# A change to a kernel

A Trainium2 kernel in raw Bass. Each change is traced through the code before it is run; then its result is given, and at the end why.

## The inputs

The reference program's inputs, by name, type and shape:

~~~text
x: float32 [8, 128, 512]
itok_B_3_7: int32 [8]
itok_Bx16_0_63: int32 [8, 16]
itok_B_207_1644: int32 [8]
L0_cond_weight: float32 [8, 512, 512]
L0_attn_wq: float32 [512, 512]
L0_attn_wk: float32 [512, 128]
L0_attn_wv: float32 [512, 128]
L0_attn_wo: float32 [512, 512]
L0_cond2_Wq: float32 [4096, 512]
L0_cond2_Wk: float32 [1024, 512]
L0_cond2_Wv: float32 [1024, 512]
L0_cond2_Wo: float32 [512, 4096]
L0_cond2_q_norm_w: float32 [128]
L0_cond2_k_norm_w: float32 [128]
L0_cond2_k_cache: float32 [64, 32, 8, 128]
L0_cond2_v_cache: float32 [64, 32, 8, 128]
L0_ffn_gate: float32 [8, 16]
L0_ffn_kernel: float32 [512, 512]
L0_ffn_bias: float32 [512]
L0_ffn_lora_A: float32 [16, 32, 512]
L0_ffn_lora_B: float32 [16, 512, 32]
L0_ffn_lora_A_shared: float32 [32, 512]
L0_ffn_lora_B_shared: float32 [512, 32]
~~~

## The kernel

This version passes the check below. Parts that the changes do not touch are left out, as marked.

~~~python
from contextlib import ExitStack
import numpy as np
import concourse.bass as bass
from concourse import mybir
F32 = mybir.dt.float32
R32 = mybir.dt.float32r
BF16 = mybir.dt.bfloat16
I32 = mybir.dt.int32
ALU = mybir.AluOpType
ACT = mybir.ActivationFunctionType
AX = mybir.AxisListType
P = 128
B = 8
D = 512
C = D // P
H1, KV1, HD1 = 32, 8, 16
R1 = H1 // KV1
QKV1 = (H1 + 2 * KV1) * HD1
SCALE1 = HD1 ** -0.5
STEPS = B * KV1
H2, KV2, HD2 = 32, 8, 128
R2 = H2 // KV2
PAGES, PAGE, PAGES_ROW = 64, 32, 16
CACHED = PAGE * PAGES_ROW
KEYS = CACHED + P
KC = KEYS // P
SCALE2 = 1.0 / float(np.sqrt(HD2))
EPS = 1e-6
QC = R2 * HD2
WC = QC + 2 * HD2
GROUPS = KV2 * B
HALF = HD2 // 2
N_LORA, RANK = 16, 32
GJ = 8
LFLAT = D * RANK // GJ
MASKED = -1e30
LOWEST = -3e38
MAGIC_ROUND = 12582912.0
TWO_PI_PARTS = (6.28125, 0.0019350051879882812, 3.019916050561733e-07)
PI_SAFE = 3.1415925
RSQRT_MAGIC = 0x5F3759DF
def build_program(nc, I, out):
    ctx = ExitStack()
    with ctx:
        def sb(name, shape, dt=F32, scope=ctx):
            return scope.enter_context(nc.sbuf_tensor(name, shape, dt))
        def sem(name):
            return ctx.enter_context(nc.semaphore(name))
        x1_dram = nc.dram_tensor("x1_dram", [B, P, D], F32, kind="Internal").ap()
        tabs_dram = nc.dram_tensor("tabs_dram", [B, P, 4 * HD2], F32, kind="Internal").ap()
        aeff_dram = nc.dram_tensor("aeff_dram", [GJ, B, LFLAT], F32, kind="Internal").ap()
        beff_dram = nc.dram_tensor("beff_dram", [GJ, B, LFLAT], F32, kind="Internal").ap()
        bank = [ctx.enter_context(nc.psum_tensor(f"bank{i}", [P, 512], F32)) for i in range(4, 8)]
        pair = [ctx.enter_context(nc.psum_tensor(f"pair{i}", [P, 2, 512], F32)) for i in range(2)]
        b0, b1, b2, b3 = (pair[0][:, 0, :], pair[0][:, 1, :], pair[1][:, 0, :], pair[1][:, 1, :])
        b4, b5, b6, b7 = (t[:, :] for t in bank)
        xT_h = sb("xT_h", [P, C, B * P], R32)
        xT_l = sb("xT_l", [P, C, B * P], R32)
# ... lines 59 to 67 left out
        lw_raw = s1("lw_raw", [P, C, D])
        lw_h, lw_l = s1("lw_h", [P, C, D], R32), s1("lw_l", [P, C, D], R32)
        wa_h, wa_l = s1("wa_h", [P, C, QKV1], R32), s1("wa_l", [P, C, QKV1], R32)
        wo_h, wo_l = s1("wo_h", [P, C, D], R32), s1("wo_l", [P, C, D], R32)
        xr = [s1(f"xr{k}", [P, C, P]) for k in range(2)]
# ... lines 73 to 78 left out
        causal = s1("causal", [P, P])
        ids = s1("ids", [1, B], I32)
        lens_i = s1("lens_i", [P, B], I32)
        pos = s1("pos", [P, B])
        tok_no = s1("tok_no", [P, 1])
        inv_freq = s1("inv_freq", [P, HALF])
        qw, kw = s1("qw", [P, HD2]), s1("kw", [P, HD2])
        gate_bd = s1("gate_bd", [P, GJ * B])
        acc_flat = acc2[:, :, :].rearrange("p b d -> p (b d)")
        AN = B * HALF
# ... lines 89 to 91 left out
        LH = LFLAT // 2
        la = kv[0][:, :, :].rearrange("p c n -> p (c n)")
        leff = kv[1][0:GJ * B, :, :].rearrange("p c n -> p (c n)")
        raw = ExitStack()
        w_raw, wo_raw = sb("w_raw", [P, C, QKV1], F32, raw), sb("wo_raw", [P, C, D], F32, raw)
        raw.close()
        qT = [s1(f"qT{k}", [P, H1 // 2, P], R32) for k in range(2)]
        kT = [s1(f"kT{k}", [P, KV1 // 2, P], R32) for k in range(2)]
# ... lines 100 to 156 left out
        def ev(name):
            if name not in sems:
                sems[name] = sem(name)
            return sems[name]
        counted = {}
        def after(eng, ins, name, n=1):
            counted[name] = counted.get(name, 0) + n
            ins.then_inc(ev(name), n)
            eng.wait_ge(ev(name), counted[name])
        def wait(eng, name, n):
            if n >= 1:
                eng.wait_ge(ev(name), n)
        def f32(ap):
            return ap.bitcast(F32)
        def split_mm(pe, o, pairs, part=0, parts=1):
            size = len(pairs) // parts
            for n in range(size * part, size * (part + 1)):
                ah, al, bh, bl = pairs[n]
                pe.matmul(o, ah, bh, start=(n == 0), stop=False)
                pe.matmul(o, ah, bl, start=False, stop=False)
                last = pe.matmul(o, al, bh, start=False, stop=(n == len(pairs) - 1))
            return last
        def st_constants(who, e):
            if who == "sp":
                e.dma_start(ids[:, :], I["lora_ids"]).then_inc(ev("ld_ids"), 16)
                e.dma_start(page_ids[:, :], I["page_ids"]).then_inc(ev("ld_pages"), 16)
                e.dma_start(lens_i[:, :], I["lens"].partition_broadcast(P)).then_inc(ev("ld_small"), 16)
                e.dma_start(inv_freq[:, :], I["inv_freq"].partition_broadcast(P)).then_inc(ev("ld_small"), 16)
                e.dma_start(qw[:, :], I["q_norm_w"].partition_broadcast(P)).then_inc(ev("ld_small"), 16)
                e.dma_start(kw[:, :], I["k_norm_w"].partition_broadcast(P)).then_inc(ev("ld_small"), 16)
            if who == "pool":
                after(e, e.memset(ident[:, :], 0.0), "po_setup")
                after(e, e.affine_select(out=ident[:, :], in_=ident[:, :], compare_op=ALU.not_equal,
                                         fill=1.0, base=0, pattern=[[-1, P]], channel_multiplier=1), "po_setup")
                e.tensor_copy(ident_r[:, :], ident[:, :]).then_inc(ev("po_ident"), 1)
                after(e, e.memset(causal[:, :], 0.0), "po_setup")
                e.affine_select(out=causal[:, :], in_=causal[:, :], compare_op=ALU.is_ge, fill=MASKED,
                                base=0, pattern=[[-1, P]], channel_multiplier=1).then_inc(ev("po_causal"), 1)
                e.iota(key_no, pattern=[[1, CACHED]], base=0, channel_multiplier=0,
                       allow_small_or_imprecise_dtypes=True).then_inc(ev("po_iota"), 1)
                e.iota(tok_no[:, :], pattern=[[0, 1]], base=0, channel_multiplier=1,
                       allow_small_or_imprecise_dtypes=True).then_inc(ev("po_iota"), 1)
                e.memset(gate_bd[:, :], 0.0).then_inc(ev("po_gate0"), 1)
                e.memset(key_mask[:, :, CACHED:], 0.0).then_inc(ev("po_mask0"), 1)
        def st_lora_eff(who, e, which):
            src, dst = ((I["lora_a"], aeff_dram), (I["lora_b"], beff_dram))[which // 2]
            half = which % 2
            if who == "sp":
                if which == 0:
                    wait(e, "po_gate0", 1)
                    for j in range(GJ):
                        e.dma_start(gate_bd[N_LORA * j:N_LORA * (j + 1), B * j:B * (j + 1)],
                                    I["gate_t"]).then_inc(ev("ld_gate"), 16)
                wait(e, "pe_leff", 2 * which)
                e.dma_start(la, src[:, LH * half:LH * (half + 1)]).then_inc(ev("ld_la"), 16)
                wait(e, "dv_leff", 2 * (which + 1))
                e.dma_start(dst.rearrange("j b n -> (j b) n")[:, LH * half:LH * (half + 1)], leff)\
                    .then_inc(ev("st_leff"), 16)
            if who == "pe":
                if which == 0:
                    wait(e, "ld_gate", 16 * GJ)
                wait(e, "ld_la", 16 * (which + 1))
                for k in range(2):
                    wait(e, "dv_leff", 2 * which + k - 1)
                    e.matmul((b4, b5)[k][0:GJ * B, :], gate_bd[:, :], la[:, 512 * k:512 * (k + 1)],
                             start=True, stop=True).then_inc(ev("pe_leff"), 1)
            if who == "dve":
                wait(e, "st_leff", 16 * which)
                for k in range(2):
                    wait(e, "pe_leff", 2 * which + k + 1)
                    e.tensor_copy(leff[:, 512 * k:512 * (k + 1)], (b4, b5)[k][0:GJ * B, :]).then_inc(ev("dv_leff"), 1)
        def st_masks(who, e):
            if who == "dve":
                link = lambda ins: after(e, ins, "dv_tab")
                wait(e, "ld_small", 64)
                wait(e, "po_iota", 2)
                link(e.tensor_copy(lens[:, :], lens_i[:, :]))
                link(e.tensor_scalar(out=pos[:, :], in0=lens[:, :], scalar1=tok_no[:, 0:1], scalar2=None, op0=ALU.add))
                wait(e, "po_mask0", 1)
                for b in range(B):
                    e.tensor_scalar(out=key_mask[:, b, 0:CACHED], in0=key_no, scalar1=lens[:, b:b + 1],
                                    scalar2=MASKED, op0=ALU.is_ge, op1=ALU.mult).then_inc(ev("dv_mask"), 1)
        def st_angles(who, e):
# ... lines 240 to 255 left out
        def st_table(who, e, n):
            w, t = ((qw, 0), (qw, 1), (kw, 0), (kw, 1))[n]
            if who == "dve":
# ... lines 259 to 267 left out
                wait(e, "st_tab", 16 * n)
                for half in range(2):
                    f = cos if t == 0 else (ang, sin)[half]
                    part = half if t == 0 else 1 - half
                    e.tensor_tensor(tab[:, :, HALF * half:HALF * (half + 1)], f,
                                    w[:, HALF * part:HALF * (part + 1)].unsqueeze(1).broadcast_to([P, B, HALF]),
                                    ALU.mult).then_inc(ev("dv_tabn"), 1)
            if who == "sp":
                wait(e, "dv_tabn", 2 * (n + 1))
                e.dma_start(tabs_dram[:, :, HD2 * n:HD2 * (n + 1)].rearrange("b p d -> p b d"),
                            tab).then_inc(ev("st_tab"), 16)
        def st_weights1(who, e, kind):
            raw, hi, lo = ((w_raw, wa_h, wa_l), (wo_raw, wo_h, wo_l))[kind]
            if who == "sp":
                e.dma_start(raw[:, :, :], I[("w_qkv1", "w_o1")[kind]]).then_inc(ev("ld_w1"), 16)
            if who == "dve":
                wait(e, "ld_w1", 32)
                after(e, e.tensor_copy(hi[:, :, :], raw[:, :, :]), "dv_w1h")
                e.tensor_tensor(lo[:, :, :], raw[:, :, :], f32(hi[:, :, :]), ALU.subtract).then_inc(ev("dv_w1"), 1)
        turn_bank = {"p0": b6, "p1": b7, "0": b0, "1": b1, "2": b2}
        bank_uses = {}
        def turn_place(key):
            if key[0] == "pt":
                return f"p{key[1] % 2}"
            return "0" if key[0] == "o" else "2" if key[0] == "tq" and key[2] in (1, 3) else "1"
        def turn(key):
            where = turn_place(key)
            order = bank_uses.setdefault(where, [])
            if key not in order:
                order.append(key)
            return where, order.index(key)
        def turn_claim(pe, key):
            where, n = turn(key)
            wait(pe, f"turn_free_{where}", n)
            return turn_bank[where]
        def filled(e, key):
            if key in bank_uses.get(turn_place(key), ()):
                where, n = turn(key)
                wait(e, f"turn_ready_{where}", n + 1)
        def emptied(e, key):
            if key in bank_uses.get(turn_place(key), ()):
                where, n = turn(key)
                wait(e, f"turn_free_{where}", n + 1)
        def turn_ready(ins, key):
            ins.then_inc(ev(f"turn_ready_{turn(key)[0]}"), 1)
        def turn_read(e, key):
            filled(e, key)
            return turn_bank[turn(key)[0]]
        def turn_done(ins, key):
            ins.then_inc(ev(f"turn_free_{turn(key)[0]}"), 1)
        def evac_split(who, e, key, dst_h, dst_l, name):
            if who == "act":
                t = turn_read(e, key)
                e.activation(dst_h, t, ACT.Copy).then_inc(ev(f"ac_{name}"), 1)
            if who == "dve":
                t = turn_read(e, key)
                counted[name] = counted.get(name, 0) + 1
                wait(e, f"ac_{name}", counted[name])
                ins = e.tensor_tensor(dst_l, t, f32(dst_h), ALU.subtract)
                turn_done(ins, key)
        def flat(ap):
            return ap.rearrange("p a b -> p (a b)")
        def st_load1(who, e, b):
            if who == "sp":
                if b == 0:
                    wait(e, "ld_ids", 16)
                    st_load1.regs = [e.alloc_register(f"lora_id{k}") for k in range(B)]
                    e.load(st_load1.regs, ids[0:1, :])
                wait(e, "po_lw", b)
                w = e.snap(st_load1.regs[b], min_val=0, max_val=7)
                e.dma_start(lw_raw[:, :, :], I["lora_w"][bass.ds(w, 1), :, :, :].rearrange("a p c n -> (a p) c n"))\
                    .then_inc(ev("ld_lw"), 16)
                wait(e, "po_x", b - 1)
                e.dma_start(xr[b % 2][:, :, :], I["x_t"][:, :, P * b:P * (b + 1)]).then_inc(ev(f"ld_xr{b % 2}"), 16)
        def st_loadx(who, e, b):
            if who == "sp":
                wait(e, "dv_x1", b - 1)
                e.dma_start(x_in[b % 2][:, :], I["x"][b, :, :]).then_inc(ev(f"ld_x{b % 2}"), 16)
        def st_split1(who, e, b):
            cols = slice(P * b, P * (b + 1))
            if who == "dve":
                wait(e, "ld_lw", 16 * (b + 1))
                wait(e, "pe_cond", b)
                e.tensor_copy(lw_h[:, :, :], lw_raw[:, :, :]).then_inc(ev("dv_lw"), 1)
                wait(e, f"ld_xr{b % 2}", 16 * (b // 2 + 1))
                e.tensor_copy(xT_h[:, :, cols], xr[b % 2][:, :, :]).then_inc(ev("dv_x"), 1)
            if who == "pool":
                wait(e, "dv_lw", b + 1)
                wait(e, "pe_cond", b)
                e.tensor_tensor(lw_l[:, :, :], lw_raw[:, :, :], f32(lw_h[:, :, :]), ALU.subtract).then_inc(ev("po_lw"), 1)
                wait(e, "dv_x", b + 1)
                e.tensor_tensor(xT_l[:, :, cols], xr[b % 2][:, :, :], f32(xT_h[:, :, cols]), ALU.subtract).then_inc(ev("po_x"), 1)
        def st_cond(who, e, b, part):
            cols = slice(P * b, P * (b + 1))
            if who == "pe":
                wait(e, "po_lw", b + 1)
                wait(e, "po_x", b + 1)
                wait(e, "dv_x1", b - 2)
                last = split_mm(e, b0, [(xT_h[:, c, cols], xT_l[:, c, cols], lw_h[:, c, :], lw_l[:, c, :])
                                        for c in range(C)], part, 2)
                if part == 1:
                    last.then_inc(ev("pe_cond"), 1)
            if who == "act" and part == 1:
                wait(e, "pe_cond", b + 1)
                filled(e, ("h", b - 1))
                e.activation(h_sb[:, :], b0, ACT.Copy).then_inc(ev("ac_h"), 1)
        def st_hT(who, e, b):
            if who == "pe":
                wait(e, "ac_h", b + 1)
                t = turn_claim(e, ("h", b))
                for c in range(C):
                    last = e.transpose(t[:, P * c:P * (c + 1)], h_sb[:, P * c:P * (c + 1)], ident[:, :])
                turn_ready(last, ("h", b))
            else:
                if who in ("act", "dve"):
                    wait(e, "pe_qkv", 2 * b)
                evac_split(who, e, ("h", b), flat(hT_h[:, :, :]), flat(hT_l[:, :, :]), "hT")
        def st_q1(who, e, b, part):
            q = b1.rearrange("p (h o d) -> p h o d", h=H1, o=1)
            if who == "pe":
                emptied(e, ("h", b))
                if b == 0:
# ... lines 390 to 399 left out
            if who == "dve" and part == 1:
                wait(e, "ac_qs", b + 1)
                e.tensor_tensor(qs[:, :, 2:4, :], q.broadcast_to([P, H1, 2, HD1]), f32(qs[:, :, 0:2, :]),
                                ALU.subtract).then_inc(ev("dv_qs"), 1)
        def st_kv1(who, e, b):
            k = b2[:, 0:KV1 * HD1].rearrange("p (h o d) -> p h o d", h=KV1, o=1)
# ... lines 406 to 416 left out
            if who == "dve":
                wait(e, "ac_vs", b + 1)
                wait(e, "ac_ks", b + 1)
                e.tensor_tensor(ks[:, :, 1::2, :], k.broadcast_to([P, KV1, 2, HD1]), f32(ks[:, :, 0::2, :]),
                                ALU.subtract).then_inc(ev("dv_ks"), 1)
                e.tensor_tensor(vs[b % 2][:, :, 1, :], v, f32(vs[b % 2][:, :, 0, :]), ALU.subtract).then_inc(ev("dv_vs"), 1)
        def st_tq(who, e, b, k):
            key = ("tq", b, k)
            src = flat(ks[:, :, :, :].rearrange("p h f d -> p h (f d)")) if k == 4 else \
                flat(qs[:, :, :, :].rearrange("p h f d -> p h (f d)"))[:, 512 * k:512 * (k + 1)]
            if who == "pe":
# ... lines 428 to 434 left out
                for j in range(4):
                    last = e.transpose(t[:, P * j:P * (j + 1)], src[:, P * j:P * (j + 1)], ident_r[:, :])
                turn_ready(last, key)
            if who == ("act", "dve")[k % 2]:
                dst = kT[b % 2][:, :, :] if k == 4 else qT[b % 2][:, 4 * k:4 * (k + 1), :]
                t = turn_read(e, key)
                wait(e, "pe_s1", 8 * (b - 1))
                if b == 0:
                    wait(e, "dv_w1", 2)
                ins = e.activation(flat(dst), t, ACT.Copy) if who == "act" else e.tensor_copy(flat(dst), t)
                turn_done(ins, key)
        def st_scores1(who, e, b, s):
            n = 8 * b + s
            half, pr = s % 2, s // 2
            rows = slice(64 * half, 64 * (half + 1))
            sc = (b4, b5)[n % 2]
            if who == "pe":
                if s == 0:
                    for k in range(5):
                        emptied(e, ("tq", b, k))
                if n == 0:
                    wait(e, "dv_leff", 8)
                wait(e, "dv_s1", 4 * (n - 1))
                for r in range(R1):
                    last = e.matmul(sc[:, P * r:P * (r + 1)], qT[b % 2][rows, 4 * pr + r, :],
                                    kT[b % 2][rows, pr, :], start=True, stop=True)
                last.then_inc(ev("pe_s1"), 1)
        def st_max1(who, e, b, s):
            n = 8 * b + s
            sc = (b4, b5)[n % 2]
            if who == "dve":
                wait(e, "pe_s1", n + 1)
                filled(e, ("pt", n - 2))
                if n == 0:
# ... lines 469 to 474 left out
        def st_exp1(who, e, b, s):
            n = 8 * b + s
            if who == "act":
                wait(e, "dv_s1", 4 * (n + 1))
                wait(e, "dv_inv1", b - 1)
                for r in range(R1):
                    e.activation(p1[n % 2][:, r, :], p1[n % 2][:, r, :], ACT.Exp, bias=nm1[n % 2][:, r:r + 1],
                                 scale=-1.0, accum_out=sum1[b % 2][:, R1 * s + r:R1 * s + r + 1])\
                        .then_inc(ev("ac_exp1"), 1)
        def st_pt1(who, e, b, s):
            n = 8 * b + s
            key = ("pt", n)
            if who == "pe":
                wait(e, "ac_exp1", 4 * (n + 1))
                t = turn_claim(e, key)
                for r in range(R1):
                    last = e.transpose(t[:, P * r:P * (r + 1)], p1[n % 2][:, r, :], ident[:, :])
                turn_ready(last, key)
        def st_pt1_evac(who, e, b, s):
            n = 8 * b + s
            key = ("pt", n)
            if who in ("act", "dve"):
                wait(e, "pe_pv1", n - 1)
                evac_split(who, e, key, flat(pt_h[n % 2][:, :, :]), flat(pt_l[n % 2][:, :, :]), "pt1")
        def st_pv1(who, e, b, s):
            n = 8 * b + s
            if who == "pe":
# ... lines 502 to 508 left out
                for r in range(R1):
                    o = (b3, b2)[s // 4][:, 2 * HD1 * (R1 * (s % 4) + r):][:, 0:2 * HD1]
                    v = vs[b % 2][:, s, :, :].rearrange("p a d -> p (a d)")
                    e.matmul(o, pt_h[n % 2][:, r, :], v, start=True, stop=False)
                    last = e.matmul(o, pt_l[n % 2][:, r, :], v, start=False, stop=True)
                last.then_inc(ev("pe_pv1"), 1)
        def st_osum(who, e, b, half):
            if who == "dve":
                wait(e, "pe_pv1", 8 * b + 4 * (half + 1))
                if half == 0:
                    wait(e, "dv_onorm", b)
                e.tensor_reduce(osum[:, 16 * half:16 * (half + 1), :],
                                (b3, b2)[half].rearrange("p (h a d) -> p h d a", h=16, a=2), AX.X, ALU.add)\
                    .then_inc(ev("dv_osum"), 1)
        def st_onorm(who, e, b):
            if who == "dve":
                wait(e, "ac_exp1", 32 * (b + 1))
                e.reciprocal(inv1[:, :], sum1[b % 2][:, :]).then_inc(ev("dv_inv1"), 1)
                wait(e, "dv_inv1", b + 1)
                wait(e, "dv_osum", 2 * (b + 1))
                filled(e, ("o", b - 1))
                e.tensor_tensor(o_sb[:, :].rearrange("p (h d) -> p h d", h=H1), osum[:, :, :],
                                inv1[:, :].unsqueeze(2).broadcast_to([P, H1, HD1]), ALU.mult)\
                    .then_inc(ev("dv_onorm"), 1)
        def st_oT(who, e, b):
            key = ("o", b)
            if who == "pe":
                wait(e, "dv_onorm", b + 1)
                wait(e, "ac_h", min(b + 3, B))
                t = turn_claim(e, key)
                for c in range(C):
                    last = e.transpose(t[:, P * c:P * (c + 1)], o_sb[:, P * c:P * (c + 1)], ident[:, :])
                turn_ready(last, key)
            else:
                if who in ("act", "dve"):
                    wait(e, "pe_wo1", b)
                evac_split(who, e, key, flat(oT_h[:, :, :]), flat(oT_l[:, :, :]), "oT")
        def st_wo1(who, e, b, part):
            if who == "pe":
                emptied(e, ("o", b))
                last = split_mm(e, b0, [(oT_h[:, c, :], oT_l[:, c, :], wo_h[:, c, :], wo_l[:, c, :])
                                        for c in range(C)], part, 2)
                if part == 1:
                    last.then_inc(ev("pe_wo1"), 1)
            if who == "dve" and part == 1:
# ... lines 554 to 556 left out
                wait(e, f"st_x1_{b % 2}", 16 * (b // 2))
                e.tensor_tensor(x1[b % 2][:, :], b0, x_in[b % 2][:, :], ALU.add).then_inc(ev("dv_x1"), 1)
            if who == "sp" and part == 1:
                wait(e, "dv_x1", b + 1)
                e.dma_start(x1_dram[b, :, :], x1[b % 2][:, :]).then_inc(ev(f"st_x1_{b % 2}"), 16)
        def st_x1T(who, e, b):
            key = ("x1", b)
            cols = slice(P * b, P * (b + 1))
            if who == "pe":
                wait(e, "dv_x1", b + 1)
# ... lines 567 to 570 left out
            elif who in ("act", "dve"):
                t = turn_read(e, key).rearrange("p (c t) -> p c t", c=C)
                if who == "act":
                    wait(e, "pe_cond", b + 1)
                    e.activation(xT_h[:, :, cols], t, ACT.Copy).then_inc(ev("ac_x1T"), 1)
                else:
                    wait(e, "ac_x1T", b + 1)
                    turn_done(e.tensor_tensor(xT_l[:, :, cols], t, f32(xT_h[:, :, cols]), ALU.subtract), key)
        def st_phase2(who, e):
            for order in bank_uses.values():
                emptied(e, order[-1])
            wait(e, "st_x1_0", 16 * (B // 2))
            wait(e, "st_x1_1", 16 * (B // 2))
        def st_load2(who, e, i):
            if who == "sp":
                g, b = divmod(i, B)
                if i == 0:
                    wait(e, "ld_pages", 16)
                    wait(e, "st_tab", 64)
                    wait(e, "st_leff", 64)
                    wait(e, "pe_qkv", 2 * B)
                    st_load2.regs = [e.alloc_register(f"page{k}") for k in range(PAGES_ROW)]
# ... lines 593 to 600 left out
                for k in range(PAGES_ROW):
                    page = e.snap(st_load2.regs[k], min_val=0, max_val=PAGES - 1)
                    j, c = k % (P // PAGE), k // (P // PAGE)
                    e.dma_start(kv[i % 2][PAGE * j:PAGE * (j + 1), c, :],
                                I["kv_cache"][g, bass.ds(page, 1), :, :].rearrange("a p n -> (a p) n"))\
                        .then_inc(ev(f"ld_kv{i % 2}"), 16)
        def st_wload(who, e, g, c, kind):
            if who == "sp":
                if g == 0 and c == 0:
                    wait(e, "pe_qkv", 2 * B)
                wait(e, f"po_wg{kind}", C * g + c)
                e.dma_start((wst, wost)[kind][:, :], (I["w_qkv2"], I["w_o2"])[kind][g, :, c, :])\
                    .then_inc(ev(f"ld_wg{kind}"), 16)
        def st_wsplit(who, e, g, c, kind):
            n = C * g + c
            w = g % 2
            raw, hi, lo = ((wst, wg_h[w], wg_l[w]), (wost, wog_h[w], wog_l[w]))[kind]
            if who == "dve":
                wait(e, f"ld_wg{kind}", 16 * (n + 1))
                wait(e, "pe_wo2" if kind else "pe_kv", B * (g - 1))
                e.tensor_copy(hi[:, c, :], raw[:, :]).then_inc(ev(f"dv_wg{kind}"), 1)
            if who == "pool":
                wait(e, f"dv_wg{kind}", n + 1)
                wait(e, "pe_wo2" if kind else "pe_kv", B * (g - 1))
                e.tensor_tensor(lo[:, c, :], raw[:, :], f32(hi[:, c, :]), ALU.subtract).then_inc(ev(f"po_wg{kind}"), 1)
        def st_proj(who, e, i, part):
            g, b = divmod(i, B)
            w = g % 2
            cols = slice(P * b, P * (b + 1))
            if who == "pe":
                if i == 0:
# ... lines 632 to 637 left out
                if part < 2:
                    for c in range(2 * part, 2 * part + 2):
                        e.matmul(b4, xT_h[:, c, cols], wg_h[w][:, c, 0:QC], start=(c == 0), stop=False)
                        e.matmul(b4, xT_h[:, c, cols], wg_l[w][:, c, 0:QC], start=False, stop=False)
                        last = e.matmul(b4, xT_l[:, c, cols], wg_h[w][:, c, 0:QC], start=False, stop=(c == C - 1))
# ... lines 643 to 671 left out
        def st_squares(who, e, i):
            if who == "act":
# ... lines 674 to 681 left out
                wait(e, "pe_pv", KC * (i - 1))
                e.activation(VN_h[i % 2][:, :], b5[:, HD2:2 * HD2], ACT.Copy).then_inc(ev("ac_vn"), 1)
            if who == "dve":
                wait(e, "ac_vn", i + 1)
# ... lines 686 to 720 left out
        def st_k_scale(who, e, i):
            if who == "dve":
                wait(e, "po_rstd", 2 * i + 1)
                wait(e, "po_rope", i + 1)
                e.tensor_scalar(out=qk[:, R2, :, :], in0=qk[:, R2, :, :], scalar1=rstd[:, R2:R2 + 1], scalar2=None,
                                op0=ALU.mult).then_inc(ev("dv_k_scale"), 1)
        def st_tk(who, e, i):
            if who == "pe":
                wait(e, f"ld_kv{i % 2}", 16 * PAGES_ROW * (i // 2 + 1))
                wait(e, "dv_s2", 4 * i)
                for c in range(CACHED // P):
                    last = e.transpose(b0[:, P * c:P * (c + 1)], kv[i % 2][:, c, 0:HD2], ident[:, :])
                last.then_inc(ev("pe_tk"), 1)
        def st_tk_evac(who, e, i):
            if who == "act":
                wait(e, "pe_tk", i + 1)
                wait(e, "pe_s2", 4 * i)
                e.activation(KT_h[:, 0:CACHED], b0, ACT.Copy).then_inc(ev("ac_kt"), 1)
            if who == "dve":
                wait(e, "ac_kt", i + 1)
                e.tensor_tensor(KT_l[:, 0:CACHED], b0, f32(KT_h[:, 0:CACHED]), ALU.subtract).then_inc(ev("dv_kt"), 1)
        def st_tq2(who, e, i):
            if who == "pe":
                wait(e, "dv_s2", 4 * i)
                wait(e, "po_rope", i + 1)
                for h in range(R2):
                    last = e.transpose(b1[:, P * h:P * (h + 1)], qk[:, h, :, :].rearrange("p a d -> p (a d)"),
                                       ident[:, :])
                last.then_inc(ev("pe_tq"), 1)
        def st_tq2_evac(who, e, i):
            if who == "act":
                wait(e, "pe_s2", 4 * i)
                wait(e, "pe_tq", i + 1)
                e.activation(QT_h[:, :], b1, ACT.Copy).then_inc(ev("ac_qt"), 1)
            if who == "dve":
                wait(e, "ac_qt", i + 1)
                e.tensor_tensor(QT_l[:, :], b1, f32(QT_h[:, :]), ALU.subtract).then_inc(ev("dv_qt"), 1)
        def st_tkn(who, e, i):
            if who == "pe":
                wait(e, "dv_q_rope", 2 * (i + 1))
                wait(e, "ac_sq", 5 * (i + 1))
                wait(e, "dv_k_scale", i + 1)
                e.transpose(b4[:, 0:P], qk[:, R2, :, :].rearrange("p a d -> p (a d)"), ident[:, :])\
                    .then_inc(ev("pe_tkn"), 1)
        def st_tkn_evac(who, e, i):
            if who == "act":
                wait(e, "pe_tkn", i + 1)
                wait(e, "pe_s2", 4 * i)
                e.activation(KT_h[:, CACHED:], b4[:, 0:P], ACT.Copy).then_inc(ev("ac_ktn"), 1)
            if who == "dve":
                wait(e, "ac_ktn", i + 1)
                e.tensor_tensor(KT_l[:, CACHED:], b4[:, 0:P], f32(KT_h[:, CACHED:]), ALU.subtract)\
                    .then_inc(ev("dv_ktn"), 1)
        def st_v(who, e, i):
            if who == "dve":
                wait(e, f"ld_kv{i % 2}", 16 * PAGES_ROW * (i // 2 + 1))
                wait(e, "pe_pv", KC * i - 1)
                e.tensor_copy(V_h[:, :, :], kv[i % 2][:, :, HD2:]).then_inc(ev("dv_vh"), 1)
            if who == "pool":
                wait(e, "dv_vh", i + 1)
                e.tensor_tensor(V_l[:, :, :], kv[i % 2][:, :, HD2:], f32(V_h[:, :, :]), ALU.subtract)\
                    .then_inc(ev("po_vl"), 1)
# ... lines 783 to 819 left out
        def st_norm2(who, e, i, h):
            n = 4 * i + h
            if who == "dve":
                wait(e, "ac_exp2", n + 1)
                wait(e, "po_norm", n - 3)
                e.reciprocal(inv2[:, h:h + 1], sum2[:, h:h + 1]).then_inc(ev("dv_inv2"), 1)
            if who == "pool":
                wait(e, "dv_inv2", n + 1)
                e.tensor_tensor(prob[:, h, :], prob[:, h, :], inv2[:, h:h + 1].broadcast_to([P, KEYS]), ALU.mult)\
                    .then_inc(ev("po_norm"), 1)
        def st_pt(who, e, i, c):
            n = KC * i + c
            t = (b6, b7, b2)[n % 3]
            if who == "pe":
                wait(e, "po_norm", 4 * (i + 1))
                wait(e, "dv_s2", 4 * (i + 1))
                wait(e, "dv_pt", n - 2)
                for h in range(R2):
                    last = e.transpose(t[:, P * h:P * (h + 1)], prob[:, h, P * c:P * (c + 1)], ident[:, :])
                last.then_inc(ev("pe_pt"), 1)
        def st_pt_evac(who, e, i, c):
            n = KC * i + c
            t = (b6, b7, b2)[n % 3]
            if who == "act":
                wait(e, "pe_pt", n + 1)
                wait(e, "pe_pv", n - 2)
                e.activation(PT_h[n % 3][:, :], t, ACT.Copy).then_inc(ev("ac_pt"), 1)
            if who == "dve":
                wait(e, "ac_pt", n + 1)
                e.tensor_tensor(PT_l[n % 3][:, :], t, f32(PT_h[n % 3][:, :]), ALU.subtract).then_inc(ev("dv_pt"), 1)
        def st_pv(who, e, i, c):
            n = KC * i + c
            if who == "pe":
# ... lines 853 to 861 left out
                e.matmul(b5, vh, PT_l[k][:, :], start=False, stop=False)
                e.matmul(b5, vl, PT_h[k][:, :], start=False, stop=(c == KC - 1)).then_inc(ev("pe_pv"), 1)
        def st_o(who, e, i, part):
            if who == part == "act":
                wait(e, "pe_pv", KC * (i + 1))
                wait(e, "pe_wo2", i)
                e.activation(OT_h[:, :], b5, ACT.Copy).then_inc(ev("ac_o"), 1)
            if who == part == "dve":
                wait(e, "ac_o", i + 1)
                e.tensor_tensor(OT_l[:, :], b5, f32(OT_h[:, :]), ALU.subtract).then_inc(ev("dv_o"), 1)
        def st_wo2(who, e, i):
            g, b = divmod(i, B)
            if who == "pe":
                wait(e, "dv_o", i + 1)
                wait(e, "dv_s2", min(4 * (i + 2), 4 * GROUPS))
                if b == 0:
                    wait(e, "po_wg1", C * (g + 1))
                split_mm(e, b3, [(OT_h[:, P * h:P * (h + 1)], OT_l[:, P * h:P * (h + 1)],
                                  wog_h[g % 2][:, h, :], wog_l[g % 2][:, h, :]) for h in range(R2)])\
                    .then_inc(ev("pe_wo2"), 1)
        def st_acc(who, e, i):
            g, b = divmod(i, B)
            if who == "dve":
                wait(e, "pe_wo2", i + 1)
                if g == 0:
                    e.tensor_copy(acc2[:, b, :], b3).then_inc(ev("dv_acc"), 1)
                else:
                    wait(e, "dv_acc", i - B + 1)
                    e.tensor_tensor(acc2[:, b, :], b3, acc2[:, b, :], ALU.add).then_inc(ev("dv_acc"), 1)
        def st_ffn_load(who, e):
            if who == "sp":
# ... lines 893 to 895 left out
                wait(e, "po_wg1", C * KV2)
                wait(e, "st_leff", 64)
                for c in range(C):
                    for s in range(2):
                        e.dma_start(a_eff[64 * s:64 * (s + 1), :, c, 0:RANK],
                                    aeff_dram[2 * c + s, :, :].rearrange("b (p r) -> p b r", r=RANK)).then_inc(ev("ld_f"), 16)
                e.dma_start(a_sh[:, :, :], I["a_shared"]).then_inc(ev("ld_f"), 16)
            if who == "dve":
# ... lines 904 to 906 left out
        def st_ffn_kern(who, e, c):
            if who == "sp":
                wait(e, "po_kern", c)
                e.dma_start(kst[:, :], I["ffn_kernel"][:, c, :]).then_inc(ev("ld_kern"), 16)
            if who == "dve":
                wait(e, "ld_kern", 16 * (c + 1))
                e.tensor_copy(kern_h[:, c, :], kst[:, :]).then_inc(ev("dv_kern"), 1)
            if who == "pool":
                wait(e, "dv_kern", c + 1)
                e.tensor_tensor(kern_l[:, c, :], kst[:, :], f32(kern_h[:, c, :]), ALU.subtract).then_inc(ev("po_kern"), 1)
        def st_ffn_a(who, e, n):
            r = slice(2 * n, 2 * n + 2)
            if who == "dve":
                wait(e, "dv_ash", 1)
                e.tensor_copy(a_h[:, r, :, :], a_eff[:, r, :, :]).then_inc(ev("dv_ah"), 1)
            if who == "pool":
                wait(e, "dv_ah", n + 1)
                e.tensor_tensor(a_l[:, r, :, :], a_eff[:, r, :, :], f32(a_h[:, r, :, :]), ALU.subtract).then_inc(ev("po_al"), 1)
        def st_ffn_b(who, e):
            if who == "sp":
                wait(e, "pe_kv", GROUPS)
                wait(e, "st_leff", 64)
                for j in range(GJ):
                    rj = RANK // GJ
                    e.dma_start(b_eff[rj * j:rj * (j + 1), :, :],
                                beff_dram[j, :, :].rearrange("b (r o) -> r b o", o=D)).then_inc(ev("ld_b"), 16)
                for b in range(B):
                    e.dma_start(b_eff[RANK:2 * RANK, b, :], I["b_shared"]).then_inc(ev("ld_b"), 16)
                    e.dma_start(b_eff[2 * RANK:2 * RANK + 1, b, :], I["bias"]).then_inc(ev("ld_b"), 16)
        def st_ones(who, e):
            if who == "pool":
                wait(e, "pe_wo2", GROUPS)
                for k in range(2):
                    e.memset(axT[k][2 * RANK:2 * RANK + 1, :], 1.0).then_inc(ev("po_ones"), 1)
        def st_ffn_T(who, e, b):
            k = b % 2
            t = (b0, b1)[k]
            if who == "sp":
                if b == 0:
                    wait(e, "dv_k_rope", 2 * GROUPS)
# ... lines 947 to 963 left out
            if who == "dve":
                wait(e, "ac_fT", b + 1)
                e.tensor_tensor(flat(oT3_l[k][:, :, :]), t, f32(flat(oT3_h[k][:, :, :])), ALU.subtract).then_inc(ev("dv_fT"), 1)
        def st_ffn_ax(who, e, b):
            k = b % 2
            if who == "pe":
# ... lines 970 to 975 left out
                wait(e, "ac_ax", b - 1)
                split_mm(e, (b4, b5)[k][:, 0:2 * RANK],
                         [(oT3_h[k][:, c, :], oT3_l[k][:, c, :], a_h[:, b, c, :], a_l[:, b, c, :]) for c in range(C)])\
                    .then_inc(ev("pe_ax"), 1)
            if who == "act":
                wait(e, "pe_ax", b + 1)
                wait(e, "pe_axT", b)
                e.activation(ax[:, :], (b4, b5)[k][:, 0:2 * RANK], ACT.Copy).then_inc(ev("ac_ax"), 1)
        def st_ffn_mm(who, e, b):
            k = b % 2
# ... lines 986 to 1011 left out
        def st_ffn_out(who, e, b):
            k = b % 2
            if who == "pe":
                if b == 0:
                    wait(e, "ld_b", 16 * (GJ + 2 * B))
                    wait(e, "po_ones", 2)
                wait(e, "ac_axT", b + 1)
                e.matmul((b2, b3)[k], axT[k][:, :], b_eff[:, b, :], start=False, stop=True).then_inc(ev("pe_out"), 1)
            if who == "dve":
                wait(e, "pe_out", b + 1)
                wait(e, f"ld_x1_{k}", 16 * (b // 2 + 1))
                wait(e, f"st_y{k}", 16 * (b // 2))
                e.tensor_tensor(y[k][:, :], (b2, b3)[k], x1_in[k][:, :], ALU.add).then_inc(ev("dv_y"), 1)
            if who == "sp":
                wait(e, "dv_y", b + 1)
                e.dma_start(out[b, :, :], y[k][:, :]).then_inc(ev(f"st_y{k}"), 16)
        def st_end(who, e):
            if who == "sp":
                for k in range(2):
                    wait(e, f"st_y{k}", 16 * (B // 2))
        plan = []
        ALL = ("sp", "pool", "dve", "act", "pe")
        def add(f, *a, on=ALL):
            plan.append((f, a, on))
        add(st_constants)
        add(st_load1, 0)
        add(st_weights1, 0)
        add(st_weights1, 1)
        add(st_split1, 0)
        add(st_cond, 0, 0)
        add(st_cond, 0, 1)
        add(st_load1, 1)
        add(st_lora_eff, 0)
        add(st_hT, 0)
        add(st_q1, 0, 0)
        add(st_q1, 0, 1)
        add(st_kv1, 0)
        add(st_loadx, 0)
        add(st_lora_eff, 1)
        add(st_lora_eff, 2)
        add(st_lora_eff, 3)
        add(st_split1, 1)
        add(st_load1, 2)
        for k in range(5):
            add(st_tq, 0, k)
        add(st_scores1, 0, 0)
        add(st_max1, 0, 0)
        add(st_cond, 1, 0, on=("pe",))
        add(st_cond, 1, 1, on=("pe",))
        PE, EVAC = ("pe",), ("act", "dve", "sp")
        parts = {
            0: [(st_hT, 1)],
            1: [(st_q1, 1, 0)],
            2: [(st_q1, 1, 1)],
            3: [(st_oT, -1), (st_kv1, 1)],
            4: [(st_wo1, -1, 0), (st_tq, 1, 0), (st_tq, 1, 1)],
            5: [(st_wo1, -1, 1), (st_tq, 1, 2), (st_tq, 1, 3)],
            6: [(st_cond, 2, 0)],
            7: [(st_x1T, -1), (st_cond, 2, 1)],
        }
        for n in range(STEPS + 9):
            b, s = divmod(n, 8)
            def step(f, k):
                if 0 <= k < STEPS:
                    add(f, *divmod(k, 8))
            def row(f, k, *a, on=ALL):
                if 0 <= k < B:
                    add(f, k, *a, on=on)
            step(st_pt1, n - 1)
            step(st_scores1, n + 1)
            for f, r, *a in parts[(n - 1) % 8]:
                row(f, (n - 1) // 8 + r, *a, on=EVAC)
            step(st_exp1, n)
            step(st_max1, n + 1)
            if s == 2:
                row(st_osum, b - 1, 1)
                row(st_onorm, b - 1)
            if s == 6:
                row(st_osum, b, 0)
                row(st_tq, b + 1, 4, on=PE)
            step(st_pt1_evac, n - 1)
            step(st_pv1, n - 2)
            if s == 6:
                row(st_tq, b + 1, 4, on=EVAC)
            for f, r, *a in parts[s]:
                row(f, b + r, *a, on=PE)
            if s == 1:
                row(st_split1, b + 2)
                row(st_loadx, b)
            if s == 2:
                row(st_load1, b + 3)
            if b == B - 1:
                if s < C:
                    add(st_wload, 0, s, 0)
                    add(st_wsplit, 0, s, 0)
                else:
                    add(st_wload, 0, s - C, 1)
                    add(st_wsplit, 0, s - C, 1)
                if s == 7:
                    add(st_load2, 0)
                    for part in range(3):
                        add(st_proj, 0, part)
            if n == 1:
                add(st_masks)
            if n == 3:
                add(st_angles)
            if n in (6, 9, 12, 15):
                add(st_table, n // 3 - 2)
        add(st_phase2)
        split_in = {i: [] for i in range(GROUPS)}
        for g in range(1, KV2):
            for c in range(C):
                split_in[B * (g - 1) + 1 + c].append((g, c, 0))
                split_in[B * (g - 1) + C + 1 + c].append((g, c, 1))
        add(st_load2, 1)
# ... lines 1127 to 1140 left out
        for i in range(GROUPS):
            g, b = divmod(i, B)
            nxt, prev = i + 1 < GROUPS, i > 0
            def if_next(f, *a):
                if nxt:
                    add(f, i + 1, *a)
# ... lines 1147 to 1187 left out
            if n == -1:
                add(st_ffn_load, on=("sp",))
            if n == 0:
                add(st_ffn_load, on=("dve",))
            if 0 <= n + 1 < C:
                add(st_ffn_kern, n + 1, on=("sp",))
            if 0 <= n < C:
                add(st_ffn_kern, n, on=("dve", "pool"))
                add(st_ffn_a, n)
            if n == C:
# ... lines 1198 to 1234 left out
        for f, a, on in plan:
# ... lines 1236 to 1245 left out
        def run(who, e):
            for f, a, on in plan:
                if who in on:
                    f(who, e, *a)
        block = ctx.enter_context(nc.Block())
        @block.sync
        def _(e):
            run("sp", e)
        @block.gpsimd
        def _(e):
            run("pool", e)
        @block.vector
        def _(e):
            run("dve", e)
        @block.scalar
        def _(e):
            run("act", e)
        @block.tensor
        def _(e):
            run("pe", e)
def kernel(**inputs):
# ... lines 1267 to 1272 left out
    def chunks(w):
        return con(w.reshape(-1, P, w.shape[-1]).transpose(1, 0, 2))
# ... lines 1275 to 1307 left out
    I = {k: nc.dram_tensor(f"in_{k}", v.shape, mybir.dt.from_np(v.dtype), kind="ExternalInput").ap()
         for k, v in arrays.items()}
    out = nc.dram_tensor("out_y", (B, P, D), mybir.dt.float32, kind="ExternalOutput").ap()
# ... lines 1311 to 1314 left out
~~~

## The check

Each version is built for the chip and then run in the instruction-level simulator with its race detector on. The run must end, and the outputs must be finite and agree with the reference within bounds. A version can fail by a data race, a semaphore race, a deadlock, NaN or inf, wrong values, a read of memory that it has not written, or a refusal by the build. The simulator fills memory that was never written with NaN and refuses most reads of bytes that still belong to an earlier tile.

## Change 1, to the kernel above

~~~diff
--- before.py
+++ after.py
@@ -178,7 +178,6 @@
             return last
         def st_constants(who, e):
             if who == "sp":
-                e.dma_start(ids[:, :], I["lora_ids"]).then_inc(ev("ld_ids"), 16)
                 e.dma_start(page_ids[:, :], I["page_ids"]).then_inc(ev("ld_pages"), 16)
                 e.dma_start(lens_i[:, :], I["lens"].partition_broadcast(P)).then_inc(ev("ld_small"), 16)
                 e.dma_start(inv_freq[:, :], I["inv_freq"].partition_broadcast(P)).then_inc(ev("ld_small"), 16)
@@ -198,9 +197,7 @@
                        allow_small_or_imprecise_dtypes=True).then_inc(ev("po_iota"), 1)
                 e.memset(gate_bd[:, :], 0.0).then_inc(ev("po_gate0"), 1)
                 e.memset(key_mask[:, :, CACHED:], 0.0).then_inc(ev("po_mask0"), 1)
-        def st_lora_eff(who, e, which):
-            src, dst = ((I["lora_a"], aeff_dram), (I["lora_b"], beff_dram))[which // 2]
-            half = which % 2
+        def st_lora_load(who, e, which):
             if who == "sp":
                 if which == 0:
                     wait(e, "po_gate0", 1)
@@ -208,23 +205,28 @@
                         e.dma_start(gate_bd[N_LORA * j:N_LORA * (j + 1), B * j:B * (j + 1)],
                                     I["gate_t"]).then_inc(ev("ld_gate"), 16)
                 wait(e, "pe_leff", 2 * which)
+                src, half = I[("lora_a", "lora_b")[which // 2]], which % 2
                 e.dma_start(la, src[:, LH * half:LH * (half + 1)]).then_inc(ev("ld_la"), 16)
+        def st_lora_eff(who, e, m, rows_h):
+            which, k = divmod(m, 2)
+            if who == "pe":
+                wait(e, "ac_h", rows_h)
+                if m == 0:
+                    wait(e, "ld_gate", 16 * GJ)
+                wait(e, "ld_la", 16 * (which + 1))
+                wait(e, "dv_leff", m)
+                e.matmul(b0[0:GJ * B, :], gate_bd[:, :], la[:, 512 * k:512 * (k + 1)],
+                         start=True, stop=True).then_inc(ev("pe_leff"), 1)
+            if who == "dve":
+                wait(e, "st_leff", 16 * which)
+                wait(e, "pe_leff", m + 1)
+                e.tensor_copy(leff[:, 512 * k:512 * (k + 1)], b0[0:GJ * B, :]).then_inc(ev("dv_leff"), 1)
+        def st_lora_store(who, e, which):
+            if who == "sp":
+                dst, half = (aeff_dram, beff_dram)[which // 2], which % 2
                 wait(e, "dv_leff", 2 * (which + 1))
                 e.dma_start(dst.rearrange("j b n -> (j b) n")[:, LH * half:LH * (half + 1)], leff)\
                     .then_inc(ev("st_leff"), 16)
-            if who == "pe":
-                if which == 0:
-                    wait(e, "ld_gate", 16 * GJ)
-                wait(e, "ld_la", 16 * (which + 1))
-                for k in range(2):
-                    wait(e, "dv_leff", 2 * which + k - 1)
-                    e.matmul((b4, b5)[k][0:GJ * B, :], gate_bd[:, :], la[:, 512 * k:512 * (k + 1)],
-                             start=True, stop=True).then_inc(ev("pe_leff"), 1)
-            if who == "dve":
-                wait(e, "st_leff", 16 * which)
-                for k in range(2):
-                    wait(e, "pe_leff", 2 * which + k + 1)
-                    e.tensor_copy(leff[:, 512 * k:512 * (k + 1)], (b4, b5)[k][0:GJ * B, :]).then_inc(ev("dv_leff"), 1)
         def st_masks(who, e):
             if who == "dve":
                 link = lambda ins: after(e, ins, "dv_tab")
@@ -279,9 +281,9 @@
         def st_weights1(who, e, kind):
             raw, hi, lo = ((w_raw, wa_h, wa_l), (wo_raw, wo_h, wo_l))[kind]
             if who == "sp":
-                e.dma_start(raw[:, :, :], I[("w_qkv1", "w_o1")[kind]]).then_inc(ev("ld_w1"), 16)
-            if who == "dve":
-                wait(e, "ld_w1", 32)
+                e.dma_start(raw[:, :, :], I[("w_qkv1", "w_o1")[kind]]).then_inc(ev(f"ld_w1_{kind}"), 16)
+            if who == "dve":
+                wait(e, f"ld_w1_{kind}", 16)
                 after(e, e.tensor_copy(hi[:, :, :], raw[:, :, :]), "dv_w1h")
                 e.tensor_tensor(lo[:, :, :], raw[:, :, :], f32(hi[:, :, :]), ALU.subtract).then_inc(ev("dv_w1"), 1)
         turn_bank = {"p0": b6, "p1": b7, "0": b0, "1": b1, "2": b2}
@@ -330,14 +332,15 @@
         def st_load1(who, e, b):
             if who == "sp":
                 if b == 0:
+                    e.dma_start(ids[:, :], I["lora_ids"]).then_inc(ev("ld_ids"), 16)
                     wait(e, "ld_ids", 16)
                     st_load1.regs = [e.alloc_register(f"lora_id{k}") for k in range(B)]
                     e.load(st_load1.regs, ids[0:1, :])
-                wait(e, "po_lw", b)
+                wait(e, "lw_split", b)
                 w = e.snap(st_load1.regs[b], min_val=0, max_val=7)
                 e.dma_start(lw_raw[:, :, :], I["lora_w"][bass.ds(w, 1), :, :, :].rearrange("a p c n -> (a p) c n"))\
                     .then_inc(ev("ld_lw"), 16)
-                wait(e, "po_x", b - 1)
+                wait(e, "x_split", b - 1)
                 e.dma_start(xr[b % 2][:, :, :], I["x_t"][:, :, P * b:P * (b + 1)]).then_inc(ev(f"ld_xr{b % 2}"), 16)
         def st_loadx(who, e, b):
             if who == "sp":
@@ -351,18 +354,20 @@
                 e.tensor_copy(lw_h[:, :, :], lw_raw[:, :, :]).then_inc(ev("dv_lw"), 1)
                 wait(e, f"ld_xr{b % 2}", 16 * (b // 2 + 1))
                 e.tensor_copy(xT_h[:, :, cols], xr[b % 2][:, :, :]).then_inc(ev("dv_x"), 1)
-            if who == "pool":
+            if who == ("pool" if b else "dve"):
                 wait(e, "dv_lw", b + 1)
                 wait(e, "pe_cond", b)
-                e.tensor_tensor(lw_l[:, :, :], lw_raw[:, :, :], f32(lw_h[:, :, :]), ALU.subtract).then_inc(ev("po_lw"), 1)
+                e.tensor_tensor(lw_l[:, :, :], lw_raw[:, :, :], f32(lw_h[:, :, :]), ALU.subtract).then_inc(ev("lw_split"), 1)
                 wait(e, "dv_x", b + 1)
-                e.tensor_tensor(xT_l[:, :, cols], xr[b % 2][:, :, :], f32(xT_h[:, :, cols]), ALU.subtract).then_inc(ev("po_x"), 1)
+                e.tensor_tensor(xT_l[:, :, cols], xr[b % 2][:, :, :], f32(xT_h[:, :, cols]), ALU.subtract).then_inc(ev("x_split"), 1)
         def st_cond(who, e, b, part):
             cols = slice(P * b, P * (b + 1))
             if who == "pe":
-                wait(e, "po_lw", b + 1)
-                wait(e, "po_x", b + 1)
+                wait(e, "lw_split", b + 1)
+                wait(e, "x_split", b + 1)
                 wait(e, "dv_x1", b - 2)
+                if b == 2:
+                    wait(e, "dv_leff", 4)
                 last = split_mm(e, b0, [(xT_h[:, c, cols], xT_l[:, c, cols], lw_h[:, c, :], lw_l[:, c, :])
                                         for c in range(C)], part, 2)
                 if part == 1:
@@ -374,6 +379,8 @@
         def st_hT(who, e, b):
             if who == "pe":
                 wait(e, "ac_h", b + 1)
+                if b == 0:
+                    wait(e, "po_ident", 1)
                 t = turn_claim(e, ("h", b))
                 for c in range(C):
                     last = e.transpose(t[:, P * c:P * (c + 1)], h_sb[:, P * c:P * (c + 1)], ident[:, :])
@@ -452,8 +459,6 @@
                 if s == 0:
                     for k in range(5):
                         emptied(e, ("tq", b, k))
-                if n == 0:
-                    wait(e, "dv_leff", 8)
                 wait(e, "dv_s1", 4 * (n - 1))
                 for r in range(R1):
                     last = e.matmul(sc[:, P * r:P * (r + 1)], qT[b % 2][rows, 4 * pr + r, :],
@@ -535,6 +540,8 @@
             if who == "pe":
                 wait(e, "dv_onorm", b + 1)
                 wait(e, "ac_h", min(b + 3, B))
+                if b < 2:
+                    wait(e, "dv_leff", 6 + 2 * b)
                 t = turn_claim(e, key)
                 for c in range(C):
                     last = e.transpose(t[:, P * c:P * (c + 1)], o_sb[:, P * c:P * (c + 1)], ident[:, :])
@@ -1033,27 +1040,26 @@
         ALL = ("sp", "pool", "dve", "act", "pe")
         def add(f, *a, on=ALL):
             plan.append((f, a, on))
+        add(st_load1, 0)
         add(st_constants)
-        add(st_load1, 0)
-        add(st_weights1, 0)
-        add(st_weights1, 1)
+        add(st_weights1, 0, on=("sp",))
+        add(st_weights1, 1, on=("sp",))
         add(st_split1, 0)
+        add(st_load1, 1)
+        add(st_weights1, 0, on=("dve",))
         add(st_cond, 0, 0)
         add(st_cond, 0, 1)
-        add(st_load1, 1)
-        add(st_lora_eff, 0)
         add(st_hT, 0)
         add(st_q1, 0, 0)
         add(st_q1, 0, 1)
         add(st_kv1, 0)
-        add(st_loadx, 0)
-        add(st_lora_eff, 1)
-        add(st_lora_eff, 2)
-        add(st_lora_eff, 3)
         add(st_split1, 1)
-        add(st_load1, 2)
         for k in range(5):
             add(st_tq, 0, k)
+        add(st_weights1, 1, on=("dve",))
+        add(st_loadx, 0)
+        add(st_load1, 2)
+        add(st_lora_load, 0)
         add(st_scores1, 0, 0)
         add(st_max1, 0, 0)
         add(st_cond, 1, 0, on=("pe",))
@@ -1069,6 +1075,7 @@
             6: [(st_cond, 2, 0)],
             7: [(st_x1T, -1), (st_cond, 2, 1)],
         }
+        lora_ticks = (1, 2, 4, 5, 9, 10, 17, 18)
         for n in range(STEPS + 9):
             b, s = divmod(n, 8)
             def step(f, k):
@@ -1081,6 +1088,8 @@
             step(st_scores1, n + 1)
             for f, r, *a in parts[(n - 1) % 8]:
                 row(f, (n - 1) // 8 + r, *a, on=EVAC)
+            if n - 1 in lora_ticks:
+                add(st_lora_eff, lora_ticks.index(n - 1), 0, on=("dve",))
             step(st_exp1, n)
             step(st_max1, n + 1)
             if s == 2:
@@ -1111,6 +1120,13 @@
                     add(st_load2, 0)
                     for part in range(3):
                         add(st_proj, 0, part)
+            if n in lora_ticks:
+                add(st_lora_eff, lora_ticks.index(n), b + 2, on=PE)
+            if n in (3, 6, 11, 19):
+                which = (3, 6, 11, 19).index(n)
+                add(st_lora_store, which)
+                if which < 3:
+                    add(st_lora_load, which + 1)
             if n == 1:
                 add(st_masks)
             if n == 3:
~~~

### Trace

1. Hunks in order.
- st_constants: the `ids` DMA leaves (semaphore `ld_ids`).
- st_lora_eff becomes st_lora_load (sp; `la`, `gate_bd`, `ld_la`), st_lora_eff(m, rows_h) (pe and dve; bank b0 instead of b4/b5; `pe_leff`, `dv_leff`) and st_lora_store (sp; `leff`, `st_leff`).
- st_weights1: `ld_w1` becomes `ld_w1_0` and `ld_w1_1`, each waited at 16.
- st_load1: holds the `ids` DMA; `po_lw`/`po_x` become `lw_split`/`x_split`.
- st_split1: for b = 0 the low parts move from pool to dve.
- st_cond: renamed waits, and `dv_leff` 4 at b = 2.
- st_hT: `po_ident` wait at b = 0.
- st_scores1: `dv_leff` 8 wait removed.
- st_oT: `dv_leff` 6 + 2b for b < 2.
- Prologue plan: reordered, weights split per engine, kind 1 on dve now after the five st_tq.
- Main loop: `lora_ticks`, stores at n = 3, 6, 11, 19 and loads at n = 3, 6, 11.

2. `ids`. sp in st_load1(0) issues the DMA with +16 on `ld_ids`, then `wait(e, "ld_ids", 16)`, then `e.load`. The Trainium skill's DMA page says that only the full 16 means the data has landed, and 16 is what is waited for. Closed.

3. `lw_split` has two writers. Could the pool increment for b = 1 meet a wait meant for the dve increment? pool at b = 1 runs `wait(e, "dv_lw", 2)` and `wait(e, "pe_cond", 1)`. `pe_cond` 1 comes after PE waited `lw_split` 1 and `x_split` 1. Both dve increments therefore precede both pool increments. Closed by `wait(e, "pe_cond", b)`.

4. Same-engine read on dve at b = 0: `lw_h` is written with +1 on `dv_lw`, then the subtract is behind `wait(e, "dv_lw", 1)`; `xT_h` likewise is behind `dv_x` 1. The Vector page warns that its DRAIN is no fence for a read after write, and explicit waits stand here. The inputs are SBUF fp32 views, legal on Vector.

5. st_weights1 semaphores. kind 0 on dve waits `ld_w1_0` 16, copies `wa_h` with `after(..., "dv_w1h")` reaching 1, then writes `wa_l` and makes `dv_w1` 1. kind 1 waits `ld_w1_1` 16, brings `dv_w1h` to 2 and `dv_w1` to 2. One DMA per semaphore, so 16 is exact. The counts are consistent with the per-engine emission order.

6. Position of kind 1. dve's program, from the new plan:
- st_constants: nothing on dve.
- st_split1(0): `dv_lw` 1, `dv_x` 1, `lw_split` 1, `x_split` 1.
- st_weights1(0): `dv_w1` 1.
- st_hT(0): its dve half.
- st_q1(0), st_kv1(0): their dve halves.
- st_split1(1).
- st_tq(0, 0..4).
- st_weights1(1): the increment to `dv_w1` 2.

Does any dve instruction ahead of the last item need `dv_w1` at 2?

7. In st_tq the evacuation branch is `if who == ("act", "dve")[k % 2]:`. For k = 0, 2, 4 it is act; for k = 1, 3 it is dve. Inside, both engines run `if b == 0:` then `wait(e, "dv_w1", 2)`. At (b = 0, k = 1) dve therefore waits for `dv_w1` >= 2. The printed increments of `dv_w1` are one in each st_weights1 dve half. By then only kind 0 has issued, so the value is 1. The second increment sits later in dve's own stream, after st_tq(0,1) and st_tq(0,3), and an engine wait holds the instructions behind it.

8. Could the helper skip this wait? `wait` emits `wait_ge` whenever n >= 1; here n = 2. Could `("tq", 0, 1)` be removed from dve? The plan entry is `add(st_tq, 0, k)` with `on=ALL`. Could another engine give the increment? `add(st_weights1, 1, on=("dve",))` runs on dve alone, and the sp entry only issues the load. In the old plan both kinds stood before st_split1(0), so the value was already 2 at this point. The wait guards the early-closed `w_raw`/`wo_raw` space before `qT` and `kT` are written. The cycle is real: dve waits for its own later instruction. act at k = 0 waits for the same value.

9. Is something else met earlier? sp: st_load1(0), constants, two weight loads, st_load1(1) waiting `lw_split` 1 (dve supplies it from st_split1(0)), then st_loadx(0), then st_load1(2) waiting `lw_split` 2, reachable through pool. The weight loads write `w_raw`/`wo_raw` before any `qT` write, since act and dve are both blocked at `dv_w1` 2. No overlap race arises there.

10. `ident`: st_hT(0) on PE waits `po_ident` 1; that increment is on the copy that follows the `affine_select` chained by `after(..., "po_setup")`. Closed.

11. b0 for lora. The first use is m = 0 at n = 1, PE waiting `ac_h` 2, so act has read row 1's cond result. Then `dv_leff` m orders each reuse, `dv_leff` 4 guards st_cond(2), and st_oT waits 6 and 8. The removed `dv_leff` 8 wait protected b4/b5, which lora no longer touches. This part holds in the printed lines, but execution never gets there.

12. Left-out lines of st_q1, st_kv1, st_tq (PE part) and the block ahead of `run` are not seen. The st_q1 part may carry its own weight wait; no conclusion is drawn from it. The deadlock rests on the printed evacuation branch of st_tq.

13. Weighing: the semaphore handover and the b0 reuse close. The dve self-wait on `dv_w1` 2 is certain on every schedule and comes in the prologue, before any attention step. Forecast: dve stops at st_tq(0, 1) with `dv_w1` at 1, act stops at st_tq(0, 0), the rest follow, and the run deadlocks.

Verdict before the run: it deadlocks (chance of passing: 3 in 100).

### Result

The version failed with a data race.

~~~text
RaceCondition: Single-core race (core 0)
WRITE(x_in0) without proper synchronization with prior op WRITE(x_in0) that updates ld_x0 to 16, but this WRITE only waited on ld_x0 >= 0. Both are SDMA packets (numbered per (queue, engine) ring, over the whole run, in the order their producers registered them): prior is packets on HWDGE queue of SP (qSPDynamicHW) engines 0,1,2,3,4,5,6,7,8,9,10,11,12,13,14,15 (#12 on engine 0); current is packets on HWDGE queue of SP (qSPDynamicHW) engines 0,1,2,3,4,5,6,7,8,9,10,11,12,13,14,15 (#24 on engine 0): same ring (engine 0), but no packet from #12 up to (not including) #24 carries DMB or WB, and a bi [cut]
Prior Instruction I-79 :  SP DMACopy out=[dt.float32@x_in0_set:[[512, 128], [1, 512]]] in=[dt.float32@in_x_set:[[512, 128], [1, 512]]] queue=qSPDynamicHW mode=Copy oob_is_err=True cce_op=AluOpType.bypass single_packet=False ant_dge_precooked=True  update:S[ld_x0]+=16
Current Instruction I-100 :  SP DMACopy out=[dt.float32@x_in0_set:[[512, 128], [1, 512]]] in=[dt.float32@in_x_set:[[512, 128], [1, 512]]] queue=qSPDynamicHW mode=Copy oob_is_err=True cce_op=AluOpType.bypass single_packet=False ant_dge_precooked=True  update:S[ld_x0]+=16
~~~

## Trying a fix

`x_in0` is written twice: I-79 is `add(st_loadx, 0)`; I-100 is `row(st_loadx, b)` at n = 1, where b = 0 again. `wait(e, "dv_x1", b - 1)` is empty there, hence `ld_x0 >= 0`. The message is cut after "a bi"; packets #12 and #24 share a ring, which does not order two writes. Before the change, later `la` loads completed after I-79, and `sp` learned it through `ld_la`, `pe_leff` and `dv_leff`; the moved plan lines removed that chain. One load suffices, so the prologue copy goes; a wait would merely preserve redundancy. Step 7's deadlock is separate: `dv_w1` 2 must precede `st_tq(0, 1)`. Moving kind 1 beside kind 0, still after `st_split1(0)`, also avoids dependence on left-out `st_q1` waits. No other printed load is planned twice.

~~~diff
--- before.py
+++ after.py
@@ -1048,4 +1048,5 @@
         add(st_load1, 1)
         add(st_weights1, 0, on=("dve",))
+        add(st_weights1, 1, on=("dve",))
         add(st_cond, 0, 0)
         add(st_cond, 0, 1)
@@ -1057,6 +1058,4 @@
         for k in range(5):
             add(st_tq, 0, k)
-        add(st_weights1, 1, on=("dve",))
-        add(st_loadx, 0)
         add(st_load1, 2)
         add(st_lora_load, 0)
~~~

Row 0 is then loaded once, at n = 1, well before `st_wo1` adds it at n = 13. `dv_w1` reaches 2 before any dve wait on it. The main risk is the left-out wait on `ld_x0` in `st_wo1`: a count that included the duplicate would now deadlock, though 16 per load is likelier. The lora turns on b0 recount cleanly through `ac_h` and `dv_leff`. Another hidden ordering by DMA completion remains possible, so a pass is likely but not certain. Chance of passing: 80 in 100.

The patched version passed the check.

The run confirms that both plan edits together pass; neither was run alone, so the predicted deadlock is not proven by a run, and nothing ran on a chip. The patch cures the race by removing a redundant load, and gives up kind 1's place behind `st_tq`. Keeping the prologue load and skipping b = 0 in the loop would also serve. The forecast's "adds it at n = 13" is PE's tick; dve adds at n = 14. Its `ld_x0` count was a guess.

## Why change 1 failed

The deciding rule comes from the Trainium skill's DMA page and the message: one ring does not order two writes. The page also says that a DMA's semaphore write lands only after every earlier write from that SDMA engine, and before the change this rule made the wait on the later `la` load cover the first row load too. Both loads bring the same bytes of `I["x"][0]`, so the chip harm of this pair is unclear.

The trace in hindsight. Step 9 asked whether something else is met earlier and missed the race. It followed sp through "then st_loadx(0), then st_load1(2) waiting `lw_split` 2, reachable through pool", and stopped there. Its "No overlap race arises there" speaks only of the `w_raw`/`wo_raw` space, for which it holds. It did not follow sp into the loop. Step 13's ranking assumed that the stalled dve stops everything first. On the way to the second load sp needs `lw_split` 2, `x_split` 1 and `po_gate0` 1; the latest of these in the plan, `lw_split` 2, rests on st_split1(1), before dve's st_tq. The left-out lines of st_q1 could add a wait, but the message shows that sp reached the second load.

The dve wait in steps 6 to 8 holds in the printed code. That deadlock was not seen in a run, as the race was reported first. The patched version does not have it, because st_weights1(1) on dve now stands ahead of dve's st_tq.

To carry over. When work is moved out of a prologue, list each queue's remaining instructions into the first loop trips, look for bytes that one DMA writes and a later DMA writes or reads, and check whether a removed completion chain had ordered the two. A stall found on one engine does not come first until the other queues have been followed as far as they can run.
